# A change to a kernel

A Trainium2 kernel in raw Bass. Each change is traced through the code before it is run; then its result is given, and at the end why.

## The inputs

The reference program's inputs, by name, type and shape:

~~~text
L0_attn_x: float32 [4, 1024, 256]
L0_attn_W_Q: float32 [512, 256]
L0_attn_W_K: float32 [512, 256]
L0_attn_W_V: float32 [512, 256]
L0_attn_W_g_w: float32 [512, 256]
L0_attn_W_g_b: float32 [512]
L0_attn_W_O: float32 [256, 512]
L0_attn_decay_log: float32 [8]
L0_ffn_gate_w: float32 [8, 256]
L0_ffn_gate_up_proj: float32 [8, 2048, 256]
L0_ffn_down_proj: float32 [8, 256, 1024]
L1_attn_Wq: float32 [256, 256]
L1_attn_bq: float32 [256]
L1_attn_Wk: float32 [256, 256]
L1_attn_bk: float32 [256]
L1_attn_Wv: float32 [256, 256]
L1_attn_bv: float32 [256]
L1_ffn_w_gate: float32 [704, 256]
L1_ffn_w_up: float32 [704, 256]
L1_ffn_w_down: float32 [256, 704]
~~~

## The kernel

This version passes the check below. Parts that the changes do not touch are left out, as marked.

~~~python
from contextlib import ExitStack
import concourse.bass as bass
from concourse import mybir
F32 = mybir.dt.float32
F32R = mybir.dt.float32r
U32 = mybir.dt.uint32
I32 = mybir.dt.int32
ALU = mybir.AluOpType
ACT = mybir.ActivationFunctionType
AX = mybir.AxisListType
P = 128
B, SEQ, DM = 4, 1024, 256
NT = B * SEQ // P
NC = SEQ // P
KD = DM // P
NH, DK = 8, 64
# ... lines 17 to 26 left out
LN_EPS = 1e-5
DEN_EPS = 1e-6
GONE = -2.0 ** 126
class Steps:
    def __init__(self, sem):
        self.sem, self.base, self.n = sem, 0, 0
    def begin(self, base):
        self.base, self.n = base, 0
    def one(self):
        self.n += 1
        return 1
    def value(self):
        return self.base + self.n
# ... lines 40 to 69 left out
        after = sb("after", [P, P])
# ... lines 71 to 146 left out
def stage_linear_attention(nc, g):
    with ExitStack() as ctx:
# ... lines 149 to 167 left out
        add = sb("add", [P, 2, 4 * HV])
        pre = sb("pre", [P, B, DM])
        x1 = sb("x1", [P, B, DM])
        x1T = sb("x1T", [P, B, KD, P])
        stats = sb("stats", [P, B, 6])
        mv = sb("mv", [P, B, 2])
        vare = sb("vare", [P, B])
        rstd = sb("rstd", [P, B])
# ... lines 176 to 191 left out
        pause = sb("pause", [P, 1])
# ... lines 193 to 205 left out
        dve_step, route_step, y_done = sem("dve_step"), sem("route_step"), sem("y_done")
        var_ready, rstd_done, x1_done = sem("var_ready"), sem("rstd_done"), sem("x1_done")
# ... lines 208 to 227 left out
        with nc.Block() as block:
            @block.sync
            def _(sp):
                def one(c, first):
                    if not first:
                        sp.wait_ge(tanh_done, c * B)
                    sp.dma_start(xT[:, :, :], g.xT[c]).then_inc(xT_in, 16)
                    if not first:
                        sp.wait_ge(var_ready, c)
                    sp.dma_start(xin[:, :, :], g.x_rows[c]).then_inc(x_in, 16)
# ... lines 238 to 241 left out
            def _(pe):
# ... lines 243 to 314 left out
                def scores(c, b, first):
# ... lines 316 to 319 left out
                    for i in range(NM):
                        for odd in range(2):
                            rows = slice(DK * odd, DK * odd + DK)
# ... lines 323 to 363 left out
                def one(c, first, last):
                    if not last:
                        project(c, first)
                        turn_k(c, 0, first)
                        scores(c, 0, first)
                        turn_k(c, 1, first)
                    if not first:
                        output(c)
                    if not last:
                        scores(c, 1, first)
                        values(c, 0, 0, first)
                    if not first:
                        turn_x1(c)
                    if not last:
                        values(c, 0, 1, first)
                        turn_k(c, 2, first)
                        values(c, 1, 0, first)
                        scores(c, 2, first)
                        values(c, 1, 1, first)
                    if not first:
                        logits(c)
                    if not last:
                        turn_k(c, 3, first)
                        values(c, 2, 0, first)
                        scores(c, 3, first)
                        values(c, 2, 1, first)
                        values(c, 3, 0, first)
                    if not first:
                        ranks(c)
                    if not last:
                        values(c, 3, 1, first)
# ... lines 395 to 434 left out
                def one(c, first, last):
                    if not last:
                        project(c, first)
                    if not first:
                        output(c)
                        turn_x1(c)
                        router(c)
                rounds(act, one)
            @block.vector
            def _(dve):
# ... lines 445 to 536 left out
                def choose(c, part):
# ... lines 538 to 545 left out
                    elif part == 1:
# ... lines 547 to 555 left out
                        dve.wait_ge(route_step, route.value())
# ... lines 557 to 560 left out
                        dve.wait_ge(route_step, route.value())
# ... lines 562 to 565 left out
                    elif part == 2:
                        dve.wait_ge(route_step, route.value())
# ... lines 568 to 571 left out
                        dve.wait_ge(route_step, route.value())
# ... lines 573 to 577 left out
                        dve.wait_ge(route_step, route.value())
# ... lines 579 to 584 left out
                def place(c):
# ... lines 586 to 588 left out
                    for b in range(B):
                        dve.wait_ge(route_step, route.value())
# ... lines 591 to 593 left out
                    dve.wait_ge(route_step, route.value())
# ... lines 595 to 601 left out
                    dve.wait_ge(route_step, route.value())
                    nc.vector.tensor_tensor(at[:, :, :].rearrange("p (b k) e -> p b k e", k=2),
                                            pick[:, :, :].rearrange("p (b k) e -> p b k e", k=2),
                                            rank[:, :, :].unsqueeze(2).to_broadcast([P, B, 2, NE]),
                                            ALU.mult).then_inc(route_step, route.one())
                    dve.wait_ge(route_step, route.value())
                    nc.vector.tensor_reduce(slot[:, :], at[:, :, :], AX.X,
                                            ALU.add).then_inc(route_step, route.one())
                    dve.wait_ge(route_step, route.value())
# ... lines 611 to 657 left out
                nc.vector.memset(pause[:, :], 0.0).then_inc(begun, 1)
                rounds(dve, one)
            @block.gpsimd
            def _(pool):
                def decay_q(c, first):
                    for m in range(NM):
# ... lines 664 to 667 left out
                        nc.gpsimd.tensor_tensor(q_dec[:, m, :].rearrange("p (b i) -> p b i", i=P),
                                                qk[:, m, :].rearrange("p (b i) -> p b i", i=P),
                                                g.q_decay[:, m, :].unsqueeze(1).to_broadcast([P, B, P]),
                                                ALU.mult).then_inc(qdec_done, 1)
                def spread(c):
                    pool.wait_ge(var_ready, c)
                    nc.gpsimd.tensor_tensor(rstd[:, :], vare[:, :], g.neg_half[:, 0:B],
                                            ALU.pow).then_inc(rstd_done, 1)
                def carry(c, b):
# ... lines 677 to 679 left out
                    nc.gpsimd.tensor_tensor(state, state,
                                            g.chunk_decay[:, :].unsqueeze(2).to_broadcast([P, NM, 2 * HV]),
                                            ALU.mult).then_inc(state_step, 1)
# ... lines 683 to 697 left out
                def one(c, first, last):
                    if not last:
                        decay_q(c, first)
                    if not first:
                        spread(c)
                    if not last:
                        for b in range(B - 1):
                            carry(c, b)
                    if not first:
                        send(c)
                    if not last:
                        carry(c, B - 1)
                rounds(pool, one)
                pool.wait_ge(sent, 32 * B * NC)
def plan_blocks(nc, g):
    with ExitStack() as ctx:
# ... lines 714 to 733 left out
        with nc.Block() as block:
            @block.vector
            def _(dve):
# ... lines 737 to 781 left out
                chained(nc.vector.tensor_tensor(g.slot_of[:, :], g.slot_of[:, :], moved[:, :], ALU.subtract))
# ... lines 783 to 792 left out
def stage_experts(nc, g):
    with ExitStack() as ctx:
# ... lines 795 to 818 left out
        turned, x_hi_done, x_lo_done = sem("turned"), sem("x_hi_done"), sem("x_lo_done")
        gate_full, gate_free = sem("gate_full"), sem("gate_free")
        up_full, up_free = sem("up_full"), sem("up_free")
        tanh_done, h_hi_done, h_lo_done = sem("tanh_dn"), sem("h_hi_done"), sem("h_lo_done")
        y_full, y_free, stored = sem("y_full"), sem("y_free"), sem("y_stored")
# ... lines 824 to 827 left out
        with nc.Block() as block:
            @block.sync
            def _(sp):
                def load(i, first):
                    row = sp.value_load(g.blk_row[0:1, bass.ds(i, 1)], min_val=0, max_val=NE * STR)
                    sp.wait_ge(turned, i * 2)
# ... lines 834 to 849 left out
            def _(pe):
                def turn(i):
                    pe.wait_ge(xs_in, i * 16 + 16)
                    pe.wait_ge(x_lo_done, i * 2)
                    for d in range(KD):
# ... lines 855 to 857 left out
                        mm.then_inc(turned, 1)
                def up(i):
                    pe.wait_ge(x_lo_done, i * 2 + 2)
                    for m in range(NMF):
                        pe.wait_ge(up_lo_done, i * NMF + m + 1)
                        for s, (ps, free, full) in enumerate(((gate_ps, gate_free, gate_full),
                                                              (up_ps, up_free, up_full))):
# ... lines 865 to 873 left out
                def down(i):
                    pe.wait_ge(down_lo_done, i + 1)
                    pe.wait_ge(y_free, i * 2)
                    for t in range(TB):
                        out = y_ps[t // 2][:, (t % 2) * DM:(t % 2 + 1) * DM]
                        cols = slice(t * P, (t + 1) * P)
                        for m in range(NMF):
                            if t == 0:
                                pe.wait_ge(h_lo_done, i * NMF + m + 1)
                            nc.tensor.matmul(out, h_hi[:, m, cols], down_hi[:, m, :], start=(m == 0), stop=False)
                            nc.tensor.matmul(out, h_hi[:, m, cols], down_lo[:, m, :], start=False, stop=False)
                            mm = nc.tensor.matmul(out, h_lo[:, m, cols], down_hi[:, m, :],
                                                  start=False, stop=(m == NMF - 1))
                        if t % 2:
                            mm.then_inc(y_full, 1)
                def one(i, more):
                    up(i)
                    if more:
                        turn(i + 1)
                    down(i)
# ... lines 894 to 896 left out
            def _(act):
# ... lines 898 to 905 left out
                def cut_x(i):
                    for d in range(KD):
                        act.wait_ge(turned, i * 2 + d + 1)
                        nc.scalar.copy(x_hi[:, d, :], turn_ps[d][:, :]).then_inc(x_hi_done, 1)
                def cut_h(i, m):
                    act.wait_ge(up_free, i * NMF + m + 3)
                    if m == 0:
                        act.wait_ge(y_full, i * 2)
                    nc.scalar.copy(h_hi[:, m, :], h[:, m % 2, :]).then_inc(h_hi_done, 1)
                def one(i, more):
                    for m in range(NMF + 1):
                        if m < NMF:
                            act.wait_ge(gate_full, i * NMF + m + 1)
                            act.wait_ge(gate_free, i * NMF + m + 1)
                            nc.scalar.activation(tanh[:, m % 2, :], gate_ps[m % 2][:, :], ACT.Tanh,
                                                 scale=0.5).then_inc(tanh_done, 1)
                        if m:
                            cut_h(i, m - 1)
                            if more:
                                act.wait_ge(up_full, i * NMF + m)
                                cut_up(i + 1, m - 1)
                    if more:
                        cut_x(i + 1)
                    act.wait_ge(stored, i * 16)
                    for k in range(2):
                        act.wait_ge(y_full, i * 2 + k + 1)
                        nc.scalar.copy(y_out[:, 2 * k:2 * k + 2, :],
                                       y_ps[k][:, :].rearrange("p (t n) -> p t n", t=2)).then_inc(y_free, 1)
                    act.wait_ge(y_free, i * 2 + 2)
                    act.dma_start(g.expert_out[bass.ds(i * BLK, BLK), :].rearrange("(t p) d -> p t d", p=P),
                                  y_out[:, :, :]).then_inc(stored, 16)
                    if more:
                        cut_down(i + 1)
# ... lines 939 to 945 left out
            def _(dve):
                def rest_x(i):
                    for d in range(KD):
                        dve.wait_ge(x_hi_done, i * 2 + d + 1)
                        nc.vector.tensor_tensor(x_lo[:, d, :], turn_ps[d][:, :], x_hi[:, d, :].bitcast(F32),
                                                ALU.subtract).then_inc(x_lo_done, 1)
                def rest_h(i, m):
                    dve.wait_ge(h_hi_done, i * NMF + m + 1)
                    nc.vector.tensor_tensor(h_lo[:, m, :], h[:, m % 2, :], h_hi[:, m, :].bitcast(F32),
                                            ALU.subtract).then_inc(h_lo_done, 1)
                def one(i, more):
                    for m in range(NMF + 1):
                        if m < NMF:
                            dve.wait_ge(tanh_done, i * NMF + m + 1)
                            nc.vector.scalar_tensor_tensor(out=silu[:, m % 2, :], in0=tanh[:, m % 2, :], scalar=1.0,
                                                           in1=gate_ps[m % 2][:, :], op0=ALU.add,
                                                           op1=ALU.mult).then_inc(gate_free, 1)
                            dve.wait_ge(up_full, i * NMF + m + 1)
                            dve.wait_ge(gate_free, i * NMF + m + 3)
                            nc.vector.scalar_tensor_tensor(out=h[:, m % 2, :], in0=silu[:, m % 2, :], scalar=0.5,
                                                           in1=up_ps[m % 2][:, :], op0=ALU.mult,
                                                           op1=ALU.mult).then_inc(up_free, 1)
                        if m:
                            rest_h(i, m - 1)
                    if more:
                        rest_x(i + 1)
# ... lines 972 to 976 left out
            def _(pool):
                def rest_up(i, m):
                    pool.wait_ge(up_hi_done, i * NMF + m + 1)
                    nc.gpsimd.tensor_tensor(up_lo[:, m, :], up_raw[:, m * PIECE:(m + 1) * PIECE],
                                            up_hi[:, m, :].bitcast(F32), ALU.subtract).then_inc(up_lo_done, 1)
                def rest_down(i):
                    pool.wait_ge(down_hi_done, i + 1)
                    nc.gpsimd.tensor_tensor(down_lo[:, :, :], down_raw[:, :].rearrange("p (m n) -> p m n", m=NMF),
                                            down_hi[:, :, :].bitcast(F32), ALU.subtract).then_inc(down_lo_done, 1)
# ... lines 986 to 989 left out
def stage_combine(nc, g):
    with ExitStack() as ctx:
# ... lines 992 to 1001 left out
        pre = sb("pre2", [P, B, DM])
        x2 = sb("x2", [P, B, DM])
        x2T = sb("x2T", [P, KD, B * P])
        stats, mv = sb("stats2", [P, B, 6]), sb("mv2", [P, B, 2])
        vare, rstd, pause = sb("vare2", [P, B]), sb("rstd2", [P, B]), sb("pause2", [P, 1])
# ... lines 1007 to 1009 left out
        slots_ready, gathered = sem("slots_ready"), [sem("gathered0"), sem("gathered1")]
        combined, dve_step = sem("combined"), sem("dve_step2")
        var_ready, rstd_done, x2_done = sem("var_ready2"), sem("rstd_done2"), sem("x2_done")
        turned, turn_free, kept = sem("turned2"), sem("turn_free2"), sem("kept2")
        qk_full, qk_free, v_full, v_free = sem("qk_full"), sem("qk_free"), sem("v_full"), sem("v_free")
        def rounds(eng, one):
            for s in range(2):
                one(s, s, 0, True)
            with eng.Fori(1, NC // 2) as j:
                for s in range(2):
                    one(2 * j + s, s, j, False)
        with nc.Block() as block:
# ... lines 1022 to 1028 left out
            def _(pool):
                def one(c, s, j, first):
                    if not first:
                        pool.wait_ge(gathered[s], j * 128)
                    nc.gpsimd.tensor_copy(slot_u[:, s, :], g.slot_of[:, bass.ds(c * 2 * B, 2 * B)]
                                          ).then_inc(slots_ready, 1)
                    pool.wait_ge(slots_ready, c + 1)
                    if not first:
                        pool.wait_ge(combined, c - 1)
                    nc.gpsimd.tensor_tensor(pause_pool[:, :], g.neg_half[:, 0:1], g.neg_half[:, 1:2], ALU.add)
                    for a in range(2 * B):
                        nc.gpsimd.indirect_dma_start(
                            out=y[:, s, a, :], out_offset=None, in_=g.expert_out,
                            in_offset=bass.IndirectOffsetOnAxis(ap=slot_u[:, s, a:a + 1], axis=0)
                        ).then_inc(gathered[s], 16)
                    if not (first and s == 0):
                        spread(c)
                def spread(c):
                    pool.wait_ge(var_ready, c)
                    nc.gpsimd.tensor_tensor(rstd[:, :], vare[:, :], g.neg_half[:, 0:B],
                                            ALU.pow).then_inc(rstd_done, 1)
                rounds(pool, one)
                spread(NC)
# ... lines 1052 to 1097 stand in the diff
                    pe.wait_ge(x2_done, c + 1)
                    pe.wait_ge(turn_free, c * KD)
                    for d in range(KD):
                        for b in range(B):
                            mm = nc.tensor.transpose(turn_ps[d][:, b * P:(b + 1) * P],
                                                     x2[:, b, d * P:(d + 1) * P], g.ident[:, :])
                        mm.then_inc(turned, 1)
                    pe.wait_ge(turn_free, c * KD + KD)
                    for b in range(B):
                        k = b // 2
                        if b % 2 == 0:
                            pe.wait_ge(v_free, c * 2)
                        for d in range(KD):
                            mm = nc.tensor.matmul(v_ps[k][:, (b % 2) * DM:(b % 2 + 1) * DM],
                                                  x2T[:, d, b * P:(b + 1) * P], wv[:, d, :],
                                                  start=(d == 0), stop=(d == KD - 1))
                        if b % 2:
                            mm.then_inc(v_full, 1)
                    for n in range(2 * KD):
                        w, f = (wq, wk)[n // KD], n % KD
                        if not (first and s == 0 and n < 2):
                            pe.wait_ge(qk_free, c * 2 * KD + n - 1)
                        for d in range(KD):
                            mm = nc.tensor.matmul(qk_ps[n % 2][:, :], w[:, d, f * P:(f + 1) * P], x2T[:, d, :],
                                                  start=(d == 0), stop=(d == KD - 1))
                        mm.then_inc(qk_full, 1)
# ... lines 1124 to 1126 left out
            def _(act):
                def one(c, s, j, first):
                    for d in range(KD):
                        act.wait_ge(turned, c * KD + d + 1)
                        nc.scalar.copy(x2T[:, d, :], turn_ps[d][:, :]).then_inc(turn_free, 1)
                    nc.scalar.copy(g.rows[:, bass.ds(c * B, B), :], x2[:, :, :]).then_inc(kept, 1)
                    for n in range(2 * KD):
                        f = n % KD
                        act.wait_ge(qk_full, c * 2 * KD + n + 1)
                        src = qk_ps[n % 2][:, :].rearrange("p (b i) -> p b i", b=B)
                        if n < KD:
                            nc.scalar.activation(g.q[:, f, bass.ds(c * B, B), :], src, ACT.Identity,
                                                 bias=bq[:, f:f + 1]).then_inc(qk_free, 1)
                        else:
                            nc.scalar.activation(g.k[:, f, :, bass.ds(c * P, P)], src, ACT.Identity,
                                                 bias=bk[:, f:f + 1]).then_inc(qk_free, 1)
                act.wait_ge(weights_in, 96)
                rounds(act, one)
def stage_sparse_attention(nc, g):
    with ExitStack() as ctx:
# ... lines 1147 to 1154 left out
        kept = sb("kept", [P, 2, SEQ])
        keptT = sb("keptT", [P, NC, P])
        best = sb("best32", [P, 2, TOPK])
        total, share = sb("total", [P, 2]), sb("share1", [P, 2])
        pre = sb("pre3", [P, DM])
        stats, mv = sb("stats3", [P, 6]), sb("mv3", [P, 2])
        vare, rstd, pause = sb("vare3", [P, 1]), sb("rstd3", [P, 1]), sb("pause3", [P, 1])
# ... lines 1162 to 1167 left out
        turned, turn_free, out_full, out_free = sem("turned3"), sem("turn_free3"), sem("out_full"), sem("out_free")
        ln_step = sem("ln_step")
        dve_step, var_ready, rstd_done, finished = sem("dve_step3"), sem("var_ready3"), sem("rstd_done3"), sem("finished")
        def tiles(eng, one):
            for b in range(B):
                one(b, b, True)
            with eng.Fori(1, NC) as c:
                for b in range(B):
                    one(c * B + b, b, False)
        with nc.Block() as block:
            @block.scalar
            def _(act):
# ... lines 1180 to 1183 left out
                def turn(t):
                    for k in range(2):
                        act.wait_ge(turned, t * 2 + k + 1)
# ... lines 1187 to 1201 left out
                def one(t, b, first):
                    query(t, b, first)
                    behind = not first or b >= 2
                    if behind:
                        mark(t - 2, b % 2)
                    keep_scores(t, b, first)
                    if behind:
                        turn(t - 2)
# ... lines 1210 to 1215 left out
            def _(pe):
# ... lines 1217 to 1227 left out
                def weigh(t, b):
                    s = b % 2
                    pe.wait_ge(selected, t + 1)
                    for k in range(2):
                        pe.wait_ge(turn_free, t * 2)
                        for i in range(4):
                            n = 4 * k + i
                            mm = nc.tensor.transpose(turn_ps[k][:, i * P:(i + 1) * P],
                                                     kept[:, s, n * P:(n + 1) * P], g.ident[:, :])
                        mm.then_inc(turned, 1)
                    pe.wait_ge(out_free, t)
                    for n in range(NC):
                        if n % 4 == 0:
                            pe.wait_ge(turn_free, t * 2 + n // 4 + 1)
                        mm = nc.tensor.matmul(out_ps[:, :], keptT[:, n, :], g.v[:, n * B + b, :],
                                              start=(n == 0), stop=(n == NC - 1))
                    mm.then_inc(out_full, 1)
                def one(t, b, first):
                    score(t, b, first)
                    if not first or b >= 2:
                        weigh(t - 2, (b - 2) % B)
# ... lines 1249 to 1252 left out
            def _(dve):
                steps = Steps(dve_step)
                def pausing(t):
                    if not isinstance(t, int):
                        nc.vector.memset(pause[:, :], 0.0)
                def finish(t, s, part):
                    if part == 0:
                        dve.wait_ge(out_full, t + 1)
                        dve.wait_ge(finished, t)
                        dve.wait_ge(dve_step, t * 10 + 10)
                        nc.vector.scalar_tensor_tensor(out=pre[:, :], in0=out_ps[:, :],
                                                       scalar=share[:, s:s + 1], in1=g.rows[:, t, :],
                                                       op0=ALU.mult, op1=ALU.add).then_inc(out_free, 1)
                    elif part == 1:
                        dve.wait_ge(out_free, t + 1)
                        nc.vector.bn_stats(stats[:, :], pre[:, :]).then_inc(ln_step, 1)
                    elif part == 2:
                        dve.wait_ge(ln_step, t * 2 + 1)
                        nc.vector.memset(pause_ln[:, :], 0.0)
                        nc.vector.bn_aggr(mv[:, :], stats[:, :]).then_inc(ln_step, 1)
                    elif part == 3:
                        dve.wait_ge(ln_step, t * 2 + 2)
                        nc.vector.tensor_scalar(vare[:, :], mv[:, 1:2], LN_EPS, None, ALU.add).then_inc(var_ready, 1)
                def normalise(t):
                    dve.wait_ge(rstd_done, t + 1)
                    nc.vector.tensor_scalar(g.rows[:, t, :], pre[:, :], mv[:, 0:1], rstd[:, 0:1],
                                            ALU.subtract, ALU.mult).then_inc(finished, 1)
                def one(t, b, first):
                    steps.begin(t * 10)
# ... lines 1282 to 1285 left out
                    for r in range(TOPK // 8):
# ... lines 1287 to 1290 left out
                        nc.vector.max(eight, now).then_inc(dve_step, steps.one())
                        found = steps.value()
                        if behind and r < 2:
                            finish(t - 2, s, 2 * r)
                        if r == TOPK // 8 - 1:
                            dve.wait_ge(dve_step, found)
                            nc.vector.tensor_reduce(total[:, s:s + 1], best[:, s, :], AX.X,
                                                    ALU.add).then_inc(dve_step, steps.one())
                        else:
                            dve.wait_ge(dve_step, found)
                        pausing(t)
                        nc.vector.match_replace(out=left[:, s, :], in_to_replace=eight, in_values=now,
                                                imm_value=GONE).then_inc(
                            taken if r == TOPK // 8 - 1 else dve_step, 1)
                        if r < TOPK // 8 - 1:
# ... lines 1306 to 1308 left out
                            dve.wait_ge(dve_step, steps.value())
                        now = left[:, s, :]
                    dve.wait_ge(dve_step, steps.value())
                    nc.vector.tensor_scalar(total[:, s:s + 1], total[:, s:s + 1], 1e-10, None,
                                            ALU.add).then_inc(dve_step, steps.one())
                    if behind:
                        normalise(t - 2)
                    dve.wait_ge(dve_step, steps.value())
                    nc.vector.reciprocal(share[:, s:s + 1], total[:, s:s + 1]).then_inc(dve_step, steps.one())
                    assert steps.n == 10, steps.n
# ... lines 1319 to 1324 left out
            def _(pool):
                def spread(t):
                    pool.wait_ge(var_ready, t + 1)
                    nc.gpsimd.tensor_tensor(rstd[:, :], vare[:, :], g.neg_half[:, 0:1],
                                            ALU.pow).then_inc(rstd_done, 1)
                def one(t, b, first):
                    s = b % 2
                    if not first or b >= 2:
                        spread(t - 2)
                        pool.wait_ge(turned, t * 2 - 2)
                    pool.wait_ge(marked, t + 1)
                    pool.wait_ge(scores_in, t + 1)
                    nc.gpsimd.tensor_tensor(kept[:, s, :], mask[:, :], scores[:, s, :],
                                            ALU.mult).then_inc(selected, 1)
# ... lines 1339 to 1342 left out
def stage_fp4_ffn(nc, g):
# ... lines 1344 to 1347 left out
    NKF = (FF + P - 1) // P
    LASTK = FF - (NKF - 1) * P
    HALF = FF // 2
    with ExitStack() as ctx:
# ... lines 1352 to 1365 left out
        pre, stats, mv = sb("pre4", [P, DM]), sb("stats4", [P, 6]), sb("mv4", [P, 2])
        vare, rstd, pause = sb("vare4", [P, 1]), sb("rstd4", [P, 1]), sb("pause4", [P, 1])
# ... lines 1368 to 1376 left out
        gate_full, up_full, tanh_done, h_done = sem("gate4_full"), sem("up4_full"), sem("tanh4_done"), sem("h_done")
        silu_done = sem("silu_done")
        h_scaled, hq_done, h_turned, hT_done = sem("h_scaled"), sem("hq_done"), sem("h_turned"), sem("hT_done")
        y_full, y_added, var_ready, rstd_done = sem("y4_full"), sem("y_added"), sem("var_ready4"), sem("rstd_done4")
# ... lines 1381 to 1385 left out
        def spread_out(scale, rows, n):
            return scale[0:rows, 0:n].unsqueeze(2).to_broadcast([rows, n, QB])
# ... lines 1388 to 1395 left out
        with nc.Block() as block:
            @block.sync
            def _(sp):
# ... lines 1399 to 1403 left out
                with sp.Fori(0, NC) as c:
                    sp.wait_ge(finished, c * B + B)
                    sp.dma_start(g.out_rows[c], g.rows[:, bass.ds(c * B, B), :]).then_inc(stored, 16)
                sp.wait_ge(stored, 16 * NC)
            @block.vector
            def _(dve):
                steps = Steps(step)
                def scaled(src, a, m, scale, over, rows, cols, done):
                    n = cols // QB
                    nc.vector.tensor_reduce(scale[0:rows, 0:n], by_block(src), AX.X, ALU.max,
                                            apply_absolute_value=True).then_inc(step, steps.one())
                    dve.wait_ge(step, steps.value())
                    nc.vector.tensor_scalar(scale[0:rows, 0:n], scale[0:rows, 0:n], SIXTH, 1e-12,
                                            ALU.mult, ALU.max).then_inc(step, steps.one())
                    dve.wait_ge(step, steps.value())
                    nc.vector.reciprocal(over[0:rows, 0:n], scale[0:rows, 0:n]).then_inc(step, steps.one())
                    dve.wait_ge(step, steps.value())
                    a, m = a[0:rows, 0:cols], m[0:rows, 0:cols]
                    nc.vector.tensor_tensor(by_block(a), by_block(src), spread_out(over, rows, n),
                                            ALU.mult).then_inc(step, steps.one())
                    dve.wait_ge(step, steps.value())
                    nc.vector.tensor_scalar(m.bitcast(I32), a.bitcast(I32), 0x7F800000, None,
                                            ALU.bitwise_and).then_inc(step, steps.one())
                    dve.wait_ge(step, steps.value())
                    nc.vector.tensor_scalar(m, m, 1.0, MAGIC, ALU.max, ALU.mult).then_inc(done, 1)
                def scale_x(t):
                    dve.wait_ge(xq_done, t)
                    scaled(g.rows[:, t, :], xa, xm, xscale, xover, P, DM, x_scaled)
                def act_h(t, s):
                    dve.wait_ge(tanh_done, t + 1)
                    nc.vector.scalar_tensor_tensor(out=silu[:, :].rearrange("p (a n) -> p a n", a=2),
                                                   in0=tanh[:, :].rearrange("p (a n) -> p a n", a=2), scalar=1.0,
                                                   in1=halves(gate_ps), op0=ALU.add,
                                                   op1=ALU.mult).then_inc(silu_done, 1)
                    dve.wait_ge(up_full, t + 1)
                    dve.wait_ge(silu_done, t + 1)
                    nc.vector.scalar_tensor_tensor(out=h[:, :].rearrange("p (a n) -> p a n", a=2),
                                                   in0=silu[:, :].rearrange("p (a n) -> p a n", a=2), scalar=0.5,
                                                   in1=halves(up_ps), op0=ALU.mult,
                                                   op1=ALU.mult).then_inc(h_done, 1)
# ... lines 1444 to 1447 left out
                def finish(t):
                    dve.wait_ge(y_full, t + 1)
                    dve.wait_ge(finished, t)
                    nc.vector.tensor_tensor(pre[:, :], y_ps[:, :], g.rows[:, t, :], ALU.add).then_inc(y_added, 1)
                    dve.wait_ge(y_added, t + 1)
                    nc.vector.bn_stats(stats[:, :], pre[:, :]).then_inc(ln_step, 1)
                    dve.wait_ge(ln_step, t * 2 + 1)
                    nc.vector.memset(pause[:, :], 0.0)
                    nc.vector.bn_aggr(mv[:, :], stats[:, :]).then_inc(ln_step, 1)
                    dve.wait_ge(ln_step, t * 2 + 2)
                    nc.vector.tensor_scalar(vare[:, :], mv[:, 1:2], LN_EPS, None, ALU.add).then_inc(var_ready, 1)
                def normalise(t):
                    dve.wait_ge(rstd_done, t + 1)
                    nc.vector.tensor_scalar(g.rows[:, t, :], pre[:, :], mv[:, 0:1], rstd[:, 0:1],
                                            ALU.subtract, ALU.mult).then_inc(finished, 1)
                def one(t, s, back, more):
                    steps.begin(t * 10 + 20)
                    if back(3):
                        finish(t - 3)
                    if more:
                        scale_x(t + 1)
                    act_h(t, s)
                    if back(3):
                        normalise(t - 3)
                    assert steps.n == (10 if more else 5)
                steps.begin(0)
                for k in range(3):
# ... lines 1475 to 1477 left out
                    rows, cols = raw[k].shape
                    scaled(raw[k][:, :], wa, wm, wscale, wover, rows, cols, w_scaled)
                scale_x(0)
                assert steps.n == 20
# ... lines 1482 to 1486 left out
            def _(pool):
                steps = Steps(pool_step)
                def rounded(a, m, scale, out, rows, cols, done):
                    a, m = a[0:rows, 0:cols], m[0:rows, 0:cols]
                    nc.gpsimd.tensor_tensor(a, a, m, ALU.add).then_inc(pool_step, steps.one())
                    pool.wait_ge(pool_step, steps.value())
                    nc.gpsimd.tensor_tensor(a, a, m, ALU.subtract).then_inc(pool_step, steps.one())
                    pool.wait_ge(pool_step, steps.value())
                    nc.gpsimd.tensor_tensor(by_block(out), by_block(a), spread_out(scale, rows, cols // QB),
                                            ALU.mult).then_inc(done, 1)
# ... lines 1497 to 1500 left out
                def one(t, s, back, more):
                    steps.begin(t * 4 + 8)
                    if back(3):
                        spread(t - 3)
                    if more:
                        round_x(t + 1)
                    pool.wait_ge(h_scaled, t + 1)
                    if not (isinstance(t, int) and t < 2):
                        pool.wait_ge(h_turned, t - 1)
                    rounded(ha[:, s, :], hm[:, s, :], hscale[:, s, :], hq[:, s, :], P, FF, hq_done)
                def spread(t):
                    pool.wait_ge(var_ready, t + 1)
                    nc.gpsimd.tensor_tensor(rstd[:, :], vare[:, :], g.neg_half[:, 0:1],
                                            ALU.pow).then_inc(rstd_done, 1)
                steps.begin(0)
                for k in range(3):
                    pool.wait_ge(w_scaled, k + 1)
                    rows, cols = raw[k].shape
                    rounded(wa, wm, wscale, raw[k][:, :], rows, cols, w_done)
                round_x(0)
                assert steps.n == 8
# ... lines 1522 to 1525 left out
            def _(pe):
                def turn_weights():
# ... lines 1528 to 1532 left out
                                pe.wait_ge(w_kept, n)
                            for d in range(KD):
                                for r in range(4):
                                    mm = nc.tensor.transpose(
                                        turnh_ps[:, d * 512 + r * RG:d * 512 + (r + 1) * RG],
                                        raw[k][:, (4 * part + r) * DM + d * P:(4 * part + r) * DM + (d + 1) * P],
                                        g.ident[0:RG, 0:RG])
                            mm.then_inc(w_turned, 1)
                            n += 1
                    pe.wait_ge(w_done, 3)
                    for r in range(KD):
                        pe.wait_ge(w_kept, n)
                        for k in range(NKF):
                            rows = P if k < NKF - 1 else LASTK
                            mm = nc.tensor.transpose(turnh_ps[0:rows, k * P:(k + 1) * P],
                                                     raw[2][:, r * FF + k * P:r * FF + k * P + rows], g.ident[:, :])
# ... lines 1549 to 1561 stand in the diff
                        for a in range(2):
                            for d in range(KD):
                                mm = nc.tensor.matmul(ps[:, a * 512:a * 512 + HALF], xqT[:, d, :],
# ... lines 1565 to 1571 stand in the diff
                        rows = P if k < NKF - 1 else LASTK
# ... lines 1573 to 1578 stand in the diff
                        rows = P if k < NKF - 1 else LASTK
                        mm = nc.tensor.matmul(y_ps[:, :], hqT[0:rows, k, :], downT[0:rows, k, :],
# ... lines 1581 to 1593 stand in the diff
                    nc.scalar.copy(hqT[:, 0:NKF - 1, :],
# ... lines 1595 to 1611 stand in the diff
                        n += 1
                        act.wait_ge(w_turned, n)
                        nc.scalar.copy(w[:, :, part * HALF:(part + 1) * HALF],
                                       halves(turnh_ps)).then_inc(w_kept, 1)
                for r in range(KD):
                    n += 1
                    act.wait_ge(w_turned, n)
                    nc.scalar.copy(downT[:, 0:NKF - 1, r * P:(r + 1) * P],
# ... lines 1620 to 1628 stand in the diff
        def sb(name, shape, dt=F32):
            return ctx.enter_context(nc.sbuf_tensor(name, shape, dt))
        g = Shared(ins)
        g.out = out
        g.out_rows = out.rearrange("b (c p) d -> c p b d", p=P)
        g.x_rows = g.x.rearrange("(b c p) d -> c p b d", c=NC, p=P)
        g.dispatch = nc.dram_tensor("dispatch", ((NE + 1) * STR, DM), F32, kind="Internal").ap()
        g.expert_out = nc.dram_tensor("expert_out", (NBLK * BLK, DM), F32, kind="Internal").ap()
        g.rows = sb("rows", [P, NT, DM])
        g.share = sb("share", [P, NT, 2])
        g.slot_of = sb("slot_of", [P, 2 * NT])
        g.expert_of = sb("expert_of", [P, 2 * NT])
        g.count = sb("count", [P, NE])
        g.ident = sb("ident", [P, P])
        g.iota8 = sb("iota8", [P, NE])
# ... lines 1644 to 1681 left out
def lay_out(inputs):
    import numpy as np
    def cut(w):
        rows, cols = w.shape
        return w.reshape(rows // P, P, cols).transpose(1, 0, 2)
    x = inputs["L0_attn_x"]
    gup, down = inputs["L0_ffn_gate_up_proj"], inputs["L0_ffn_down_proj"]
    arrays = {
        "x": x.reshape(B * SEQ, DM),
        "xT": x.reshape(B, NC, P, KD, P).transpose(1, 4, 3, 0, 2).reshape(NC, P, KD, B * P),
# ... lines 1692 to 1696 left out
        "downT": down.transpose(0, 2, 1).reshape(NE, FI // P, P, DM).transpose(0, 2, 1, 3).reshape(NE * P, FI // P * DM),
# ... lines 1698 to 1716 left out
~~~

## The check

Each version is built for the chip and then run in the instruction-level simulator with its race detector on. The run must end, and the outputs must be finite and agree with the reference within bounds. A version can fail by a data race, a semaphore race, a deadlock, NaN or inf, wrong values, a read of memory that it has not written, or a refusal by the build. The simulator fills memory that was never written with NaN and refuses most reads of bytes that still belong to an earlier tile.

## Change 1, to the kernel above

~~~diff
--- before.py
+++ after.py
@@ -1052,46 +1052,52 @@
             @block.vector
             def _(dve):
                 steps = Steps(dve_step)
-                def one(c, s, j, first):
-                    steps.begin(c * 3)
-                    dve.wait_ge(gathered[s], j * 128 + 128)
-                    for b in range(B):
-                        last = nc.vector.scalar_tensor_tensor(
-                            out=pre[:, b, :], in0=y[:, s, 2 * b, :], scalar=g.share[:, c * B + b, 0:1],
-                            in1=g.rows[:, c * B + b, :], op0=ALU.mult, op1=ALU.add)
-                    last.then_inc(dve_step, steps.one())
-                    dve.wait_ge(dve_step, steps.value())
-                    for b in range(B):
-                        last = nc.vector.scalar_tensor_tensor(
-                            out=pre[:, b, :], in0=y[:, s, 2 * b + 1, :], scalar=g.share[:, c * B + b, 1:2],
-                            in1=pre[:, b, :], op0=ALU.mult, op1=ALU.add)
-                    last.then_inc(combined, 1)
-                    dve.wait_ge(combined, c + 1)
-                    for b in range(B):
-                        last = nc.vector.bn_stats(stats[:, b, :], pre[:, b, :])
-                    last.then_inc(dve_step, steps.one())
-                    dve.wait_ge(dve_step, steps.value())
-                    nc.vector.memset(pause[:, :], 0.0)
-                    for b in range(B):
-                        last = nc.vector.bn_aggr(mv[:, b, :], stats[:, b, :])
-                    last.then_inc(dve_step, steps.one())
-                    dve.wait_ge(dve_step, steps.value())
-                    nc.vector.tensor_scalar(vare[:, :], mv[:, :, 1], LN_EPS, None, ALU.add).then_inc(var_ready, 1)
-                    assert steps.n == 3
-                    dve.wait_ge(rstd_done, c + 1)
-                    dve.wait_ge(turned, c * KD)
-                    dve.wait_ge(kept, c)
-                    for b in range(B):
-                        last = nc.vector.tensor_scalar(x2[:, b, :], pre[:, b, :], mv[:, b, 0:1],
-                                                       rstd[:, b:b + 1], ALU.subtract, ALU.mult)
-                    last.then_inc(x2_done, 1)
+                def add_bias(c):
                     for k in range(2):
                         dve.wait_ge(v_full, c * 2 + k + 1)
                         nc.vector.tensor_tensor(g.v[:, bass.ds(c * B + 2 * k, 2), :],
                                                 v_ps[k][:, :].rearrange("p (b n) -> p b n", b=2),
                                                 bv[:, :].unsqueeze(1).to_broadcast([P, 2, DM]),
                                                 ALU.add).then_inc(v_free, 1)
+                def one(c, s, j, first):
+                    steps.begin(c * 3)
+                    if not (first and s == 0):
+                        dve.wait_ge(x2_done, c)
+                    dve.wait_ge(gathered[s], j * 128 + 128)
+                    for b in range(B):
+                        last = nc.vector.scalar_tensor_tensor(
+                            out=pre[:, b, :], in0=y[:, s, 2 * b, :], scalar=g.share[:, c * B + b, 0:1],
+                            in1=g.rows[:, c * B + b, :], op0=ALU.mult, op1=ALU.add)
+                    last.then_inc(dve_step, steps.one())
+                    dve.wait_ge(dve_step, steps.value())
+                    for b in range(B):
+                        last = nc.vector.scalar_tensor_tensor(
+                            out=pre[:, b, :], in0=y[:, s, 2 * b + 1, :], scalar=g.share[:, c * B + b, 1:2],
+                            in1=pre[:, b, :], op0=ALU.mult, op1=ALU.add)
+                    last.then_inc(combined, 1)
+                    dve.wait_ge(combined, c + 1)
+                    for b in range(B):
+                        last = nc.vector.bn_stats(stats[:, b, :], pre[:, b, :])
+                    last.then_inc(dve_step, steps.one())
+                    dve.wait_ge(dve_step, steps.value())
+                    nc.vector.memset(pause[:, :], 0.0)
+                    for b in range(B):
+                        last = nc.vector.bn_aggr(mv[:, b, :], stats[:, b, :])
+                    last.then_inc(dve_step, steps.one())
+                    dve.wait_ge(dve_step, steps.value())
+                    nc.vector.tensor_scalar(vare[:, :], mv[:, :, 1], LN_EPS, None, ALU.add).then_inc(var_ready, 1)
+                    assert steps.n == 3
+                    if not (first and s == 0):
+                        add_bias(c - 1)
+                    dve.wait_ge(rstd_done, c + 1)
+                    dve.wait_ge(turned, c * KD)
+                    dve.wait_ge(kept, c)
+                    for b in range(B):
+                        last = nc.vector.tensor_scalar(x2[:, b, :], pre[:, b, :], mv[:, b, 0:1],
+                                                       rstd[:, b:b + 1], ALU.subtract, ALU.mult)
+                    last.then_inc(x2_done, 1)
                 rounds(dve, one)
+                add_bias(NC - 1)
             @block.tensor
             def _(pe):
                 def one(c, s, j, first):
@@ -1549,13 +1555,14 @@
                         mm.then_inc(w_turned, 1)
                         n += 1
                     pe.wait_ge(w_kept, n)
-                def gate_up(t):
+                def turn_x(t):
                     pe.wait_ge(xq_done, t + 1)
                     pe.wait_ge(xT_done, t)
                     for d in range(KD):
                         mm = nc.tensor.transpose(turnx_ps[:, d * P:(d + 1) * P], xq[:, d * P:(d + 1) * P],
                                                  g.ident[:, :])
                     mm.then_inc(x_turned, 1)
+                def gate_up(t):
                     pe.wait_ge(xT_done, t + 1)
                     pe.wait_ge(h_done, t)
                     for w, ps, full in ((gateT, gate_ps, gate_full), (upT, up_ps, up_full)):
@@ -1565,7 +1572,7 @@
                                                       w[:, d, a * HALF:(a + 1) * HALF],
                                                       start=(d == 0), stop=(d == KD - 1))
                         mm.then_inc(full, 1)
-                def down(t, s):
+                def turn_h(t, s):
                     pe.wait_ge(hq_done, t + 1)
                     pe.wait_ge(hT_done, t)
                     for k in range(NKF):
@@ -1573,6 +1580,7 @@
                         mm = nc.tensor.transpose(turnh_ps[0:rows, k * P:(k + 1) * P], hq[:, s, k * P:k * P + rows],
                                                  g.ident[:, :])
                     mm.then_inc(h_turned, 1)
+                def down(t):
                     pe.wait_ge(hT_done, t + 1)
                     pe.wait_ge(y_added, t)
                     for k in range(NKF):
@@ -1581,13 +1589,19 @@
                                               start=(k == 0), stop=(k == NKF - 1))
                     mm.then_inc(y_full, 1)
                 def one(t, s, back, more):
+                    if back(2):
+                        turn_h(t - 2, s)
                     gate_up(t)
+                    if more:
+                        turn_x(t + 1)
                     if back(2):
-                        down(t - 2, s)
+                        down(t - 2)
                 turn_weights()
+                turn_x(0)
                 rounds(pe, one)
                 for t in range(NT - 2, NT):
-                    down(t, t % 2)
+                    turn_h(t, t % 2)
+                    down(t)
             @block.scalar
             def _(act):
                 def keep(done):
@@ -1595,17 +1609,22 @@
                                    turnh_ps[:, 0:(NKF - 1) * P].rearrange("p (k i) -> p k i", i=P))
                     nc.scalar.copy(hqT[0:LASTK, NKF - 1, :],
                                    turnh_ps[0:LASTK, (NKF - 1) * P:NKF * P]).then_inc(done, 1)
-                def one(t, s, back, more):
+                def keep_x(t):
                     act.wait_ge(x_turned, t + 1)
                     nc.scalar.copy(xqT[:, :, :], turnx_ps[:, 0:KD * P].rearrange("p (d i) -> p d i", i=P)
                                    ).then_inc(xT_done, 1)
+                def one(t, s, back, more):
+                    if back(2):
+                        act.wait_ge(h_turned, t - 1)
+                        act.wait_ge(y_full, t - 2)
+                        keep(hT_done)
                     act.wait_ge(gate_full, t + 1)
                     act.wait_ge(silu_done, t)
                     nc.scalar.activation(tanh[:, :].rearrange("p (a n) -> p a n", a=2), halves(gate_ps), ACT.Tanh,
                                          scale=0.5).then_inc(tanh_done, 1)
-                    if back(2):
-                        act.wait_ge(h_turned, t - 1)
-                        keep(hT_done)
+                    if more:
+                        act.wait_ge(up_full, t + 1)
+                        keep_x(t + 1)
                 n = 0
                 for k, w in enumerate((gateT, upT)):
                     for part in range(2):
@@ -1620,9 +1639,11 @@
                                    turnh_ps[:, 0:(NKF - 1) * P].rearrange("p (k i) -> p k i", i=P))
                     nc.scalar.copy(downT[0:LASTK, NKF - 1, r * P:(r + 1) * P],
                                    turnh_ps[0:LASTK, (NKF - 1) * P:NKF * P]).then_inc(w_kept, 1)
+                keep_x(0)
                 rounds(act, one)
                 for t in range(NT - 2, NT):
                     act.wait_ge(h_turned, t + 1)
+                    act.wait_ge(y_full, t)
                     keep(hT_done)
 def build(nc, ins, out):
     with ExitStack() as ctx:
~~~

### Trace

1. Hunks in diff order.
   - Combine, DVE: `add_bias` (`v_ps`, `g.v`, `v_full`, `v_free`) leaves the end of round c. It runs in round c+1 after `var_ready`, with `add_bias(NC - 1)` at the end. A new `x2_done >= c` wait opens each round after round 0.
   - FP4, PE: `gate_up` splits into `turn_x` and `gate_up`, and `down` into `turn_h` and `down`. Touched: `turnx_ps`, `turnh_ps`, `y_ps`, `x_turned`, `h_turned`.
   - FP4, PE round: `turn_h(t-2)`, `gate_up(t)`, `turn_x(t+1)`, `down(t-2)`, with `turn_x(0)` ahead and the last two tiles behind.
   - FP4, ACT round: `keep(hT_done)` moves first with a `y_full` wait. Tanh follows, then `keep_x(t+1)` behind `up_full`. `keep_x(0)` goes ahead, and a `y_full` wait joins the tail.

2. Combine: which orderings did the old trailing `v_full` wait supply? It proved that the normalise of round c had finished before round c+1 wrote `pre`, `mv` and `rstd`.
   - `pre`: round c now begins with `dve.wait_ge(x2_done, c)`. At c=1 that needs round 0's single increment, at c=4 four, at c=7 seven. The increment is on the last of four DVE operations in one FIFO queue, so all reads of `pre`, `mv` and `rstd` are behind it.
   - `mv`: `bn_aggr` of round c is later than that wait.
   - `stats`: the previous `bn_aggr` is covered by `dve_step`; the base c*3 still meets `steps.n == 3`.
   - `vare`: Pool's read for c-1 is covered by `rstd_done >= c`, awaited in round c-1.

3. Can Pool overwrite `rstd` while DVE still reads it? Pool's `spread(c)` serves tile c-1 after `var_ready >= c`. That increment comes from DVE round c-1, after its wait for `x2_done >= c-1`, so the normalise of c-2 is complete. For c=1 there is no earlier reader. The new wait closes this too.

4. `x2` is overwritten after `turned >= c*KD` and `kept >= c`, which cover PE's transposes and ACT's copy of round c-1. Both waits remain. `y[:, s]` is refilled after `combined >= c-1`, unchanged: at c=2 that is 1, the end of round 0's second multiply.

5. `v_ps`: PE round c waits `v_free >= 2c`.
   - c=0: 0, free.
   - c=1: 2. `add_bias(0)` stands in DVE round 1 ahead of the `x2_done` increment that PE round 1 needs first.
   - c=7: 14, from `add_bias(6)` in DVE round 7.
   - `add_bias(7)` follows the loop and waits `v_full` 15 and 16, which PE round 7 supplies.
   - A `v_ps[k]` half holds 2*DM = 512 fp32, one bank, so DVE reading k=0 while PE writes k=1 meets no collision.

6. Is there a cycle? DVE round c stops at `v_full >= 2c`. PE round c-1 needs `x2_done >= c` (given), `turn_free` from ACT, and `v_free >= 2(c-1)` from `add_bias(c-2)`, done in DVE round c-1. Inside its rounds ACT waits on PE only. Pool's `spread(c+1)` needs `combined >= c` and `var_ready >= c+1`. Both precede `rstd_done >= c+1` in DVE's order, the latter ahead of `add_bias(c-1)`. No cycle. The index c-1 starts at 0 for c=1 and at 1 for the first loop trip, so `g.v` is covered from block 0 to 7 once.

7. FP4 `xqT`. Writer `keep_x(t+1)`, reader `gate_up(t)`. Formerly the transpose of the next tile came after the matmuls in PE order. Now `turn_x(t+1)` still follows `gate_up(t)`, and ACT also awaits `up_full >= t+1`, incremented by the last `up` matmul, with the gate matmuls earlier. PE matmuls complete in program order according to the Trainium skill's page "TensorE: Matmul & The Clock Gate". `gate_up(t)` awaits `xT_done >= t+1`: `keep_x(0)` gives 1 for t=0, and `keep_x(31)` in round 30 gives 32 for t=31.

8. `turnx_ps`: `turn_x(t+1)` waits `xT_done >= t+1`, so ACT's copy of tile t is finished. At t=0: 1, from `keep_x(0)`. Its source `xq` is awaited by `xq_done >= t+2`. The guard on Pool's rewrite of `xq` is left out (lines 1497 to 1500). A count such as `x_turned >= t+1` before tile t+1 would now come one PE round earlier than before, with the same meaning.

9. `hqT`: `keep` in ACT round t stores tile t-2, and the reader to clear is `down(t-3)`. The old order had `gate_full >= t+1`, later on PE than `down(t-3)`. The new wait is `y_full >= t-2`, exactly the increment of `down(t-3)`. t=2: 0, no reader. t=3: 1, `down(0)` from PE round 2. t=31: 29, `down(28)`. Tail t=30: 30 is `down(29)`, in PE round 31. Tail t=31: 31 is `down(30)`. All closed.

10. `turnh_ps`: `turn_h(t-2)` waits `hT_done >= t-2`, the copy of t-3. For tile 0 the last weight copies are covered by `pe.wait_ge(w_kept, n)` at the end of `turn_weights`. `keep` has two ACT copies and increments on the second; ACT is strict FIFO. `hq[:, s]`: s has the parity of t and so of t-2. Pool's rewrite waits `h_turned >= t-1`, which `turn_h(t-2)` supplies. `down(t)` no longer takes `s`, and its printed operands use none.

11. `gate_ps` and `up_ps`: `gate_up(t)` keeps `h_done >= t`. DVE's product follows `silu_done`, and its gate read follows `tanh_done`, so every reader of t-1 is done. `y_ps`: `down(t-2)` keeps `y_added >= t-2`, the read of t-3.

12. Deadlock over five queues, middle round t=10.
   - PE `turn_h(8)` needs `hq_done` 9, from Pool round 8, which rests on DVE round 8.
   - ACT then has `h_turned` 9 and `y_full` 8 (`down(7)`, PE round 9), and gives `hT_done` 9.
   - PE `gate_up(10)` needs `xT_done` 11 (ACT round 9) and `h_done` 10 (DVE round 9).
   - DVE round 10: `finish(7)` has `y_full` 8; `scale_x(11)` precedes `act_h(10)`.
   - Pool: `spread(7)`, then `round_x(11)`, gives `xq_done` 12 without needing `act_h(10)`.
   - PE `turn_x(11)` proceeds, ACT `keep_x(11)` follows tanh, and `down(8)` needs `hT_done` 9 and `y_added` 8 (`finish(7)`).
   Every edge points to earlier work.

13. Ends. Round 0: PE `turn_x(0)` needs only `xq_done` 1, from `round_x(0)` after DVE's `scale_x(0)`. ACT's weight copies precede `keep_x(0)`, matching PE. Round 31 has `more` false, so neither `turn_x(32)` nor `keep_x(32)` runs. Tail: `down(30)` needs `y_added` 30, the finish of tile 29, which needs `y_full` 30 from PE round 31. DVE's tail is left out, but the diff does not alter it or this order of `down`. The body of `rounds` is left out too; all engines use the same `more` and `back`.

14. Semaphore counts: each changed semaphore still has one incrementing engine and rises monotonically, so no wait can be met by a foreign increment. No buffer, dtype or operand form is new. PE's transposes and matmuls keep their operands, and ACT still writes SBUF from PSUM.

15. Weighing: no fault was found. The riskiest new access is the early `keep(hT_done)` into single-buffered `hqT`, closed by `act.wait_ge(y_full, t - 2)`. Next is the rewrite of `pre`, closed by `dve.wait_ge(x2_done, c)`. Remaining doubt lies in the omitted `round_x` and `rounds` lines. The forecast is a pass.

Verdict before the run: it passes the check (chance of passing: 92 in 100).

### Result

The version passed the check.

## Why change 1 passed

A near version failed with a data race:

~~~text
RaceCondition: Single-core race (core 0)
WRITE(pre2) without proper synchronization with prior op READ(pre2) which is DVE instruction #1571, but this WRITE is only synchronized with DVE instructions through #1570.
Prior Instruction I-3335 : DVE TensorScalarPtr wait:S[kept2]>=0 out=[dt.float32@x2_set:[[1024, 128], [1, 256]]] in=[dt.float32@pre2_set:[[1024, 128], [1, 256]], dt.float32@mv2_set:[[8, 128], [1, 1]], dt.float32@rstd2_set:[[4, 128], [1, 1]]] op0=AluOpType.subtract reverse0=False op1=AluOpType.mult reverse1=False apply_transpose=False is_tensor_scalar_addr=False is_scalar_tensor_tensor=False is_tensor_tensor_scan=False negate_second_output=False 
[cut]
~~~

From that version to this one:

~~~diff
--- before.py
+++ after.py
@@ -1062,4 +1062,6 @@
                 def one(c, s, j, first):
                     steps.begin(c * 3)
+                    if not (first and s == 0):
+                        dve.wait_ge(x2_done, c)
                     dve.wait_ge(gathered[s], j * 128 + 128)
                     for b in range(B):
~~~

The weakest place is the top of the combine stage's DVE round. `add_bias` moved from the end of round c to round c+1, and with it went the `v_full` wait. That wait had ordered the normalise of round c before the next round: PE raises `v_full` only after `pe.wait_ge(x2_done, c + 1)`. Without it, nothing that DVE awaits before its first write of `pre` in round 1 proves that the normalise has finished reading `pre`; `gathered[1]` on the first trip does not depend on it.

The near version lacks only `dve.wait_ge(x2_done, c)`. Its message names a WRITE of `pre2` against the READ by a TensorScalarPtr that writes `x2` and carries `wait:S[kept2]>=0`. That is the normalise of round 0, and its wait marks it as likely the b = 0 one. DVE was synchronised through #1570, the read is #1571. The write is likely round 1's first `scalar_tensor_tensor`.

With the line back, the write waits for `x2_done` 1, raised by the last of the four normalises. The rule that decides comes from the message: program order on DVE does not by itself order a write after an earlier read. In the FP4 stage the early `keep(hT_done)` is held by `act.wait_ge(y_full, t - 2)`; its absence was not run.

On a chip. No chip run of this version is shown, and a pass in the simulator leaves that open.

The trace in hindsight. The forecast was right. Step 2 decided it: it asked what the old trailing `v_full` wait supplied and closed `pre` with `dve.wait_ge(x2_done, c)`, the one line the near version lacks. Step 9 did the same for `hqT`: `y_full` 1 at t=3, 29 at t=31, then 30 and 31 in the tail, all as recounted. Steps 8 and 12 rested on the left-out `round_x`, and steps 12 and 13 on the left-out `rounds`; the pass settles in the simulator the doubts about them that step 15 kept open.

To carry over. When a block that ends a round is moved into the next one, list its waits and find which buffers they protected by way of other engines. Each such buffer needs a wait before its first rewrite; when the same engine reads and writes it, it still needs a wait or an explicit drain.
